# A change to a kernel

A Trainium2 kernel in Tile for eight cores. Each change is traced through the code before it is run; then its result is given, and at the end why.

## The inputs

From the reference program:

~~~python
kernel_name = 'mk_seq_preln_d1_jaxref_r8_59a183'
~~~

The reference program's inputs, by name, type and shape, before any split over the cores:

~~~text
L0_attn_x: bfloat16 [8, 512, 128]
L0_attn_qkv_w: bfloat16 [128, 16, 192]
L0_attn_qkv_b: bfloat16 [16, 192]
L0_attn_out_w: bfloat16 [16, 64, 128]
L0_attn_out_b: bfloat16 [128]
L0_ffn_Wqkv: bfloat16 [6, 128, 3072]
L0_ffn_q_scale: bfloat16 [6, 64]
L0_ffn_k_scale: bfloat16 [6, 64]
L0_ffn_Wo: bfloat16 [6, 1024, 128]
L0_ffn_ln_g: bfloat16 [6, 128]
L0_ffn_ln_b: bfloat16 [6, 128]
L0_ffn_W1: bfloat16 [6, 128, 682]
L0_ffn_b1: bfloat16 [6, 682]
L0_ffn_W2: bfloat16 [6, 341, 128]
L0_ffn_b2: bfloat16 [6, 128]
~~~

## The kernel

This version passes the check below. Lines that stand in the diff are not repeated here, as marked.

~~~python
import numpy as np
import ml_dtypes
from concourse import mybir
import concourse.bass as bass
A = mybir.AluOpType
F = mybir.ActivationFunctionType
BF = mybir.dt.bfloat16
F32 = mybir.dt.float32
NEG = -1.0e30
DEPTH = 6
EXPSET = "natural_log_exp_and_others"
def input_shard_spec():
    return {"L0_attn_x": (("core_a", "core_b", "hbm"), None, None)}
def _consts():
    half = np.arange(0, 64, 2, dtype=np.float64)
    inv_freq = 1.0 / 10000.0 ** (half / 64)
    base = (half + 0.4 * 64) / (1.4 * 64)
    def rot(pos, expo):
        m = np.zeros((64, 64))
        c, s = np.cos(pos * inv_freq), np.sin(pos * inv_freq)
        sc = base**expo
        i = np.arange(32)
        m[i, i] = c * sc
        m[i + 32, i] = -s * sc
        m[i + 32, i + 32] = c * sc
        m[i, i + 32] = s * sc
        return m
    rq = np.stack([rot(p, p / 16.0) for p in range(64)], 1)
    rk = np.stack([rot(p, -p / 16.0) for p in range(64)], 1)
    one = np.concatenate([rk, rq], 1)
    rope = np.zeros((128, 128, 128))
    rope[0:64, :, 0:64] = one
    rope[64:128, :, 64:128] = one
    rope = rope.reshape(128, -1)
    r64 = np.kron(np.eye(2), rot(-64, 4.0))
    ident = np.eye(128)
    p = np.arange(128)
    pk = p % 32
    c = np.arange(32)
    own = np.where(c[None] >= pk[:, None], 0.0, NEG)
    nxt = np.where(c[None] <= pk[:, None], 0.0, NEG)
# ... lines 42 to 61 stand in the diff
    for k, v in parts.items():
        offs[k] = (o, v.shape[1])
        o += v.shape[1]
        cols.append(v)
    b16 = ml_dtypes.bfloat16
    return np.concatenate(cols, 1).astype(b16), offs, rope.astype(b16), np.eye(128, dtype=np.float32)
def kernel(tc, ins, outs):
    nc = tc.nc
    mm = nc.tensor.matmul
    act = nc.scalar.activation
    V = nc.vector
    cst_np, offs, rope_np, idf_np = _consts()
    cst_d = nc.inline_tensor(cst_np, name="cst_tab")
    rope_d = nc.inline_tensor(rope_np, name="rope_tab")
    idf_d = nc.inline_tensor(idf_np, name="idf_tab")
    import contextlib
    with contextlib.ExitStack() as es:
        wp = es.enter_context(tc.sbuf_pool(name="wp", bufs=1))
        sm = es.enter_context(tc.sbuf_pool(name="sm", bufs=2))
        ps = es.enter_context(tc.psum_pool(name="ps", bufs=4))
        def pst(shape, H, dt=F32):
# ... lines 83 to 90 stand in the diff
        def C(k):
# ... lines 92 to 119 stand in the diff
            o += n
        for nm in ("L0_ffn_q_scale", "L0_ffn_k_scale"):
            for _ in range(2):
                nc.sync.dma_start(out=rows[:, o : o + 64], in_=ins[nm][:, :])
                o += 64
        idf = wp.tile([128, 128], F32, name="idf")
        nc.sync.dma_start(out=idf[:], in_=idf_d[:, :])
        ropes = wp.tile([128, 128, 128], BF, name="ropes")
        nc.sync.dma_start(out=ropes[:].rearrange("p a b -> p (a b)"), in_=rope_d[:, :])
        tset = nc.scalar.preload_act_table_set(EXPSET)
        epsc = wp.tile([128, 1], F32, name="epsc")
        V.memset(epsc[:], 1e-5)
# ... lines 132 to 137 stand in the diff
        cols = wp.tile([128, 11, 6], F32, name="cols")
        V.memset(cols[:], 0.0)
        for i, (o, n) in enumerate(segs):
            nc.tensor.transpose(pcols[0:n, i, 0:6], rows[0:6, o : o + n], ident[0:6, 0:6])
        for i, (o, n) in enumerate(segs):
            if n == 85:
                V.tensor_copy(cols[0:n, i, :], pcols[0:n, i, 0:6])
        for lo, hi in ((0, 2), (3, 5), (6, 11)):
            V.tensor_copy(cols[:, lo:hi, :], pcols[:, lo:hi, 0:6])
        pcol0 = pst([128, 3, 8], 1, BF)
        for c in range(3):
            nc.tensor.transpose(pcol0[:, c, :], b0r[:, c].rearrange("b t d -> b (t d)"), ident[0:8, 0:8])
        b0 = wp.tile([128, 3, 8], F32, name="b0")
        V.tensor_copy(b0[:], pcol0[:])
        b0v = wp.tile([128, 8], BF, name="b0v")
        V.tensor_copy(b0v[:], pcol0[:, 2, :])
        pob = bank(1)
        for b in range(8):
# ... lines 156 to 172 stand in the diff
            tc.add_manual_dep(later.ins, earlier.ins.name,
                              mybir.DependencyInfo(mybir.DependencyClass.NoSync, mybir.DependencyReason.SCHED_ONLY),
                              reason="row tiles of one PSUM bank")
        last_gelu = [None]
        def exp_tables():
            w = nc.scalar.preload_act_table_set(EXPSET)
            if last_gelu[0] is not None:
                nosync(w, last_gelu[0])
            return w
        def norm_av(pav, nh, h0, otile, rslot):
            V.reciprocal(rslot[:, h0 : h0 + nh], pav[:, 0:nh, 64])
            V.tensor_tensor(
                out=otile[:, h0 : h0 + nh, :], in0=pav[:, 0:nh, 0:64],
                in1=rslot[:, h0 : h0 + nh].unsqueeze(2).to_broadcast([128, nh, 64]), op=A.mult)
        HG = ((0, 6), (6, 5), (11, 5))
        def to_ot(otile, ot, off, H):
            pt = pst([128, 8, 128], H, BF)
            of = otile[:].rearrange("p h d -> p (h d)")
# ... lines 191 to 300 stand in the diff
            wo_l = sb.tile([128, 8, 128], BF, name="wo")
            nc.sync.dma_start(out=wo_l[:], in_=ins["L0_ffn_Wo"][l].rearrange("(b p) e -> p b e", p=128))
            w1_l = sb.tile([128, 682], BF, name="w1")
            nc.sync.dma_start(out=w1_l[:], in_=ins["L0_ffn_W1"][l])
# ... lines 305 to 312 stand in the diff
            b1p = sb.tile([128, 6], F32, name="b1p")
            for i in range(6):
                o, n = segs[i]
                mm(pb1[0:n, i : i + 1], lhsT=w1_l[:, o : o + n], rhs=lnb[:], start=True, stop=True, skip_group_check=True)
# ... lines 317 to 330 stand in the diff
                for i in range(4):
                    pp = pst([128, 2, 256], H)
                    for j in range(2):
                        o = 1024 * w + 256 * i + 128 * j
                        mm(pp[:, j], lhsT=wqkv[l][:, o : o + 128], rhs=xsv, start=True, stop=True)
                    act(sq[:, 2 * i : 2 * i + 2, :], pp[:], F.Square)
                    dst, sc = qk[w][:, 2 * i : 2 * i + 2, :], cols[:, 9 + w, l : l + 1]
                    if i == 3:
                        act(dst, pp[:], F.Copy, scale=sc)
                    else:
                        V.tensor_scalar(out=dst, in0=pp[:], scalar1=sc, scalar2=None, op0=A.mult)
                    yield 0.66
            for w in (1, 0):
                sq = sqs[w]
                pss = bank(H)
                for i in range(8):
                    for g in range(4):
                        mm(pss[32 * g : 32 * g + 32, 0:64], lhsT=C("sel")[:, 32 * i : 32 * i + 32],
                           rhs=sq[:, i, 64 * g : 64 * g + 64], start=(i == 0), stop=(i == 7),
                           tile_position=(0, 32 * g), skip_group_check=True)
                rn = sb.tile([128, 64], F32, name=f"rn{w}_{H}", bufs=1)
                V.tensor_scalar(out=rn[:], in0=pss[:, 0:64], scalar1=1e-24, scalar2=None, op0=A.max)
# ... lines 353 to 358 stand in the diff
                    pp = bank(H)
                    mm(pp[:], lhsT=xs[:, 1 + 128 * tb : 129 + 128 * tb],
                       rhs=wqkv[l][:, 2048 + 512 * hv : 2048 + 512 * hv + 512], start=True, stop=True)
                    act(va[tb][:, 8 * hv : 8 * hv + 8, 0:64], pp[:].rearrange("p (h d) -> p h d", d=64), F.Copy)
                    yield 0.48
                nc.sync.dma_start(out=vs[tb][32:128], in_=va[tb][0:96])
                if tb:
                    nc.sync.dma_start(out=vs[tb][0:32], in_=va[tb - 1][96:128])
            qa = sb.tile([128, 8, 256], BF, name=f"qa_{H}", bufs=1)
            kh = kx[:, :, 4 * H : 4 * H + 4, :]
# ... lines 369 to 380 stand in the diff
                dv = kh[:, :, :, 32:96] if w == 1 else qa[:].rearrange("p b (m s) -> p b m s", s=64)
                pp = pst([128, 32, 16], H)
                for pi in range(16):
                    P = 16 * j + pi
                    mm(pp[:, :, pi], lhsT=ropes[:, 64 * (1 - w) + P, :], rhs=src[:, :, P], start=True, stop=True,
                       skip_group_check=True)
                V.tensor_tensor(out=dv[:, :, :, 16 * j : 16 * j + 16], in0=pp[:].rearrange("p (b m) s -> p b m s", m=4),
                                in1=rv[:, :, 16 * j : 16 * j + 16].rearrange("p (b m) s -> p b m s", m=4), op=A.mult)
            for g in range(4):
                bcast(1, g)
                yield 0.48
            for j in range(4):
                rope(1, j)
                bcast(0, j)
                yield 0.6
            rope(0, 0)
            yield 0.6
            nch = 4 - H
            for i in range(2):
                pp = pst([128, 4, 4, 32], H)
                mm(pp[:, :, 0:nch, :], lhsT=C("r64"), rhs=kh[:, 4 * i : 4 * i + 4, 0:nch, 64:96], start=True, stop=True)
                act(kx[:, 4 * i : 4 * i + 4, 4 * H + 1 : 4 * H + 1 + nch, 0:32], pp[:, :, 0:nch, :], F.Copy)
                yield 0.48
                rope(0, 1 + i)
                yield 0.6
            rope(0, 3)
            yield 0.6
            pt_ = []
            for kb in range(2):
                pr = sb.tile([128, 2, 8, 64], BF, name=f"pr{kb}_{H}", bufs=1)
# ... lines 411 to 418 stand in the diff
                        c0, r1 = 32 * (g % 2), 64 * (g // 2)
                        for hh in range(2):
                            r = 64 * hh
# ... lines 422 to 427 stand in the diff
            HS[l, H] = pt_
        def back(l, H):
# ... lines 430 to 439 stand in the diff
                P, tb = pt_[kb], 2 * H + kb
                pavs = []
                for h0, nh in HG:
                    pav = pst([128, 6, 65], H)
                    pavs.append(pav)
                    for hi in range(nh):
                        h = h0 + hi
                        for g in range(4):
                            c0, r = 32 * (g % 2), 64 * (g // 2)
                            vv = va if g % 2 else vs
                            mm(pav[32 * g : 32 * g + 32, hi, :], lhsT=P[r : r + 64, h % 2, h // 2, c0 : c0 + 32],
                               rhs=vv[tb][r : r + 64, h, 0:65], start=(hi == 0), stop=True,
                               tile_position=(r, 32 * g), skip_group_check=True)
                yield 0.8
                for (h0, nh), pav in zip(HG, pavs):
                    norm_av(pav, nh, h0, ob, rall[:, l, 2 * H + kb])
                    yield 0.8
                to_ot(ob, ot, 128 * kb, H)
                yield 1.5
            py = bank(H)
            for b in range(8):
                mm(py[:, 0:256], lhsT=wo_l[:, b, :], rhs=ot[:, b, :], start=(b == 0), stop=(b == 7))
            ys = xsb[l % 2]
            V.tensor_tensor(out=ys[64:128, 2 + t0 : 258 + t0], in0=py[64:128, 0:256], in1=xr[64:128, t0 : t0 + 256], op=A.add)
            V.tensor_tensor(out=ys[0:64, 1 + t0 : 257 + t0], in0=py[0:64, 0:256], in1=xr[0:64, t0 : t0 + 256], op=A.add)
            V.tensor_tensor(out=x2[:, t0 : t0 + 256], in0=py[:, 0:256], in1=xr[:, t0 : t0 + 256], op=A.add)
            yield 1.8
            ysv = ys[:, 1 + t0 : 1 + t0 + 256]
            pm = bank(H)
            mm(pm[:, 0:256], lhsT=C("cent"), rhs=ysv, start=True, stop=True)
            xq = sb.tile([128, 256], BF, name=f"xq_{H}", bufs=1)
            act(xq[:], pm[:, 0:256], F.Square)
            pv = bank(H)
            mm(pv[:, 0:256], lhsT=C("ones"), rhs=xq[:], start=True, stop=True)
            rs = sb.tile([128, 256], F32, name=f"rs_{H}", bufs=1)
            act(rs[:], pv[:, 0:256], F.Ln, bias=epsc[:])
            rsb = sb.tile([128, 256], F32, name=f"rsb_{H}", bufs=1)
            act(rsb[:], rs[:], F.Exp, scale=-0.5)
            yield 1.8
            xg = sb.tile([128, 256], BF, name=f"xg_{H}", bufs=1)
            V.tensor_tensor(out=xg[:], in0=pm[:, 0:256], in1=rsb[:], op=A.mult)
            yield 0.6
            hs = []
            for c in range(3):
                pg = bank(H)
                for j, i in ((0, 3 + c), (1, c)):
                    o, n = segs[i]
                    mm(pg[0:n, 256 * j : 256 * j + 256], lhsT=w1g[:, o : o + n], rhs=xg[:], start=True, stop=True,
                       skip_group_check=True)
                gl = sb.tile([128, 256], BF, name=f"gl_{H}", bufs=3)
                hc = sb.tile([128, 256], BF, name=f"hc{c}_{H}", bufs=1)
                last_gelu[0] = act(gl[0:n, :], pg[0:n, 0:256], F.Gelu, bias=b1p[0:n, 3 + c : 4 + c])
                V.scalar_tensor_tensor(out=hc[0:n, :], in0=pg[0:n, 256:512], scalar=b1p[0:n, c : c + 1], in1=gl[0:n, :],
                                       op0=A.add, op1=A.mult)
                hs.append((hc, n))
            tsets[l, H] = exp_tables()
            po = bank(H)
            for c, (hc, n) in enumerate(hs):
                mm(po[:, 0:256], lhsT=w2_l[0:n, c, :], rhs=hc[0:n, :], start=(c == 0), stop=(c == 2))
            if l + 1 < DEPTH:
                xn_ = xsa[(l + 1) % 2]
                for lo in (64, 0):
                    o = 1 + lo // 64 + t0
                    V.scalar_tensor_tensor(out=xn_[lo : lo + 64, o : o + 256], in0=po[lo : lo + 64, 0:256],
                                           scalar=cols[lo : lo + 64, 8, l : l + 1],
# ... lines 505 to 512 stand in the diff
                try:
# ... lines 514 to 531 stand in the diff
        V.tensor_tensor(out=mine[:], in0=pf[:], in1=x1[:].rearrange("p a b -> p (a b)"), op=A.add)
        with tc.collective(replica_groups=[list(range(8))], shared_outs=[every[:]], sems=1) as cc:
            (recv,) = cc.sems
            cc.remote_dma_broadcast_einops(every[:], mine[:], remote_sem=recv, repeat="R p f -> S p R f")
            cc.wait_inc(recv, 16, acquire=[every[:]])
        for r in range(8):
            nc.sync.dma_start(out=outs[0][r].rearrange("(b p) e -> p b e", p=128),
                              in_=every[:, r, :].rearrange("p (b e) -> p b e", e=128))
~~~

## The check

Each version is built for the chip and then run in the instruction-level simulator with its race detector on. The run must end, and the outputs must be finite and agree with the reference within bounds. A version can fail by a data race, a semaphore race, a deadlock, NaN or inf, wrong values, a read of memory that it has not written, or a refusal by the build. The simulator fills memory that was never written with NaN and refuses most reads of bytes that still belong to an earlier tile. Tile gives a tile its slot at its first write; tiles of one tag take their slots in the order in which the code first writes them, while other ready work may be reordered; a deadlock over slots is found when the kernel is built.

## Change 1, to the kernel above

~~~diff
--- before.py
+++ after.py
@@ -42,20 +42,19 @@
     m64 = np.tile(np.where((p % 64 < 32)[:, None], nxt, own), (1, 2))
     m64z = m64.copy()
     m64z[0:32, 0:32] = NEG
-    mask8 = np.tile(m64, (1, 8))
-    maskz = np.tile(m64z, (1, 8))
     mask0 = np.where(p[None] >= p[:, None], 0.0, NEG)
     sel = np.zeros((128, 8, 32))
-    selt = np.zeros((128, 4, 8, 128))
+    selt = np.zeros((128, 8, 128))
+    gm = (p[:, None] // 32 == np.arange(4)[None]) * 1.0
     for i in range(8):
         for hh in range(2):
             h = 2 * i + hh
             sel[64 * hh : 64 * hh + 64, i, h] = 1.0
             for g in range(4):
-                selt[32 * g + h, g, i, 64 * hh : 64 * hh + 64] = 1.0
+                selt[32 * g + h, i, 64 * hh : 64 * hh + 64] = 1.0
     ones = np.full((128, 128), 1.0 / 128)
     parts = dict(
-        ident=ident, mask0=mask0, ones=ones, cent=np.eye(128) - ones, r64=r64, mask8=mask8, maskz=maskz,
+        ident=ident, mask0=mask0, ones=ones, cent=np.eye(128) - ones, r64=r64, m64=m64, m64z=m64z, gm=gm,
         sel=sel.reshape(128, -1), selt=selt.reshape(128, -1),
     )
     offs, cols, o = {}, [], 0
@@ -83,8 +82,7 @@
             return ps.tile(shape, dt, name=f"p{H}", tag=f"p{H}")
         def bank(H):
             return pst([128, 512], H)
-        l0_cm = tc.sbuf_pool(name="l0", bufs=1)
-        l0 = l0_cm.__enter__()
+        sb = es.enter_context(tc.sbuf_pool(name="sb", bufs=2))
         x_tok = wp.tile([128, 4, 128], BF, name="x_tok")
         nc.sync.dma_start(out=x_tok[:], in_=ins["L0_attn_x"].rearrange("o (b p) e -> p (o b) e", p=128))
         cst = wp.tile([128, cst_np.shape[1]], BF, name="cst")
@@ -92,28 +90,32 @@
             o, n = offs[k]
             return cst[:, o : o + n]
         ident = C("ident")
-        w0 = l0.tile([128, 3, 1024], BF, name="w0")
-        def load_w0(c):
-            nc.sync.dma_start(out=w0[:, c].rearrange("p (h d) -> p h d", d=64),
+        def load_w0(w0, c):
+            nc.sync.dma_start(out=w0[:, 1024 * c : 1024 * c + 1024].rearrange("p (h d) -> p h d", d=64),
                               in_=ins["L0_attn_qkv_w"][:, :, 64 * c : 64 * c + 64])
-        b0r = l0.tile([8, 3, 2, 64], BF, name="b0r")
-        load_w0(0)
+        def load_wo0(wo0):
+            nc.sync.dma_start(
+                out=wo0[:], in_=ins["L0_attn_out_w"].rearrange("(b t) d e -> (t d) b e", t=2)
+            )
+        w0 = sb.tile([128, 3072], BF, name="wqkv")
+        b0r_ = sb.tile([128, 8, 256], BF, name="sq0_0", bufs=1)
+        b0r = b0r_[0:8, 0:2].rearrange("p b t -> p (b t)")[:, 0:384].rearrange("p (c b d) -> p c b d", b=2, d=64)
+        load_w0(w0, 0)
         for c in range(3):
             nc.sync.dma_start(
                 out=b0r[:, c],
                 in_=ins["L0_attn_qkv_b"].rearrange("(b t) (c d) -> b c t d", t=2, c=3)[:, c],
             )
         nc.sync.dma_start(out=cst[:, 0:512], in_=cst_d[:, 0:512])
-        load_w0(1)
-        load_w0(2)
+        load_w0(w0, 1)
+        load_w0(w0, 2)
         nc.sync.dma_start(out=cst[:, 512:], in_=cst_d[:, 512:])
-        wo0 = l0.tile([128, 8, 128], BF, name="wo0")
-        nc.sync.dma_start(
-            out=wo0[:], in_=ins["L0_attn_out_w"].rearrange("(b t) d e -> (t d) b e", t=2)
-        )
-        ob_row = l0.tile([1, 128], BF, name="ob_row")
+        wo0 = sb.tile([128, 8, 128], BF, name="wo")
+        load_wo0(wo0)
+        ob_row = wp.tile([1, 128], BF, name="ob_row")
         nc.sync.dma_start(out=ob_row[:], in_=ins["L0_attn_out_b"].rearrange("(o e) -> o e", o=1))
-        rows = l0.tile([6, 682 + 3 * 128 + 4 * 64], BF, name="rows")
+        rows_ = sb.tile([128, 8, 256], BF, name="qk0_0", bufs=1)
+        rows = rows_[0:6].rearrange("p b t -> p (b t)")
         o = 0
         for nm, n in (("L0_ffn_b1", 682), ("L0_ffn_ln_g", 128), ("L0_ffn_ln_b", 128), ("L0_ffn_b2", 128)):
             nc.sync.dma_start(out=rows[:, o : o + n], in_=ins[nm][:, :])
@@ -132,6 +134,21 @@
         ones1 = wp.tile([1, 128], BF, name="ones1")
         V.memset(ones1[:], 1.0)
         rall = wp.tile([128, 7, 4, 16], F32, name="rall")
+        x1 = wp.tile([128, 4, 128], F32, name="x1")
+        xfin = wp.tile([128, 512], F32, name="xfin")
+        kx = wp.tile([128, 8, 8, 96], BF, name="kx")
+        nc.gpsimd.memset(kx[:, :, 0, 0:32], 0.0)
+        va = [wp.tile([128, 16, 66], BF, name=f"va{i}") for i in range(4)]
+        vs = [wp.tile([128, 16, 66], BF, name=f"vs{i}") for i in range(4)]
+        for t in va + vs:
+            nc.gpsimd.memset(t[:, :, 64:66], 1.0)
+        nc.gpsimd.memset(vs[0][0:32], 0.0)
+        def shift_bufs(nm):
+            t = wp.tile([128, 514], BF, name=nm)
+            nc.gpsimd.memset(t[64:128, 1:2], 0.0)
+            return t
+        xsa = [shift_bufs(f"xsa{i}") for i in range(2)]
+        xsb = [shift_bufs(f"xsb{i}") for i in range(2)]
         pcols = pst([128, 16, 8], 0, BF)
         segs = [(0, 128), (128, 128), (256, 85), (341, 128), (469, 128), (597, 85),
                 (682, 128), (810, 128), (938, 128), (1066, 128), (1194, 128)]
@@ -156,17 +173,17 @@
             mm(pob[0:1, 0:128], lhsT=b0v[:, b : b + 1], rhs=wo0[:, b, :], start=(b == 0), stop=(b == 7))
         obr = wp.tile([1, 128], BF, name="obr")
         V.tensor_tensor(out=obr[:], in0=pob[0:1, 0:128], in1=ob_row[:], op=A.add)
-        def ln_tok(src, dst, l):
+        def ln_tok(src, dst, nb):
             st = sm.tile([128, 4, 6], F32, name="ln_st")
             mv = sm.tile([128, 4, 2], F32, name="ln_mv")
-            for b in range(4):
+            for b in range(nb):
                 V.bn_stats(out=st[:, b, :], in_=src[:, b, :])
-            for b in range(4):
+            for b in range(nb):
                 V.bn_aggr(out=mv[:, b, :], in_=st[:, b, :])
             rs = sm.tile([128, 4], F32, name="ln_rs")
-            act(rs[:], mv[:, :, 1], F.Ln, bias=epsc[:])
-            act(rs[:], rs[:], F.Exp, scale=-0.5)
-            for b in range(4):
+            act(rs[:, 0:nb], mv[:, 0:nb, 1], F.Ln, bias=epsc[:])
+            act(rs[:, 0:nb], rs[:, 0:nb], F.Exp, scale=-0.5)
+            for b in range(nb):
                 V.tensor_scalar(out=dst[:, b, :], in0=src[:, b, :], scalar1=mv[:, b, 0:1], scalar2=rs[:, b : b + 1],
                                 op0=A.subtract, op1=A.mult)
         def nosync(later, earlier):
@@ -191,110 +208,118 @@
             for b in range(8):
                 nc.tensor.transpose(pt[:, b, :], of[:, 128 * b : 128 * b + 128], ident)
             V.tensor_copy(ot[:, :, off : off + 128], pt[:])
-        xn = sm.tile([128, 4, 128], BF, name="xn")
-        ln_tok(x_tok, xn, 0)
-        xnT = l0.tile([128, 512], BF, name="xnT")
-        ptx = pst([128, 4, 128], 0, BF)
-        for b in range(4):
-            nc.tensor.transpose(ptx[:, b, :], xn[:, b, :], ident)
-        V.tensor_copy(xnT[:], ptx[:].rearrange("p a b -> p (a b)"))
-        x1 = wp.tile([128, 4, 128], F32, name="x1")
-        qT = l0.tile([128, 8, 512], BF, name="qT")
-        kT = l0.tile([128, 8, 512], BF, name="kT")
-        v0 = l0.tile([128, 4, 16, 66], BF, name="v0")
-        V.memset(v0[:, :, :, 64:65], 1.0)
-        for b in range(8):
-            for c, dst in ((0, qT), (1, kT)):
+        def l0_qkv(b, w0, xnT, qk0, v0):
+            for c in range(2):
                 pp = bank(c)
-                mm(pp[:], lhsT=w0[:, c, 128 * b : 128 * b + 128], rhs=xnT[:], start=True, stop=True)
+                mm(pp[:], lhsT=w0[:, 1024 * c + 128 * b : 1024 * c + 128 * b + 128], rhs=xnT[:], start=True, stop=True)
+                dst = qk0[2 * c + b // 4][:, b % 4, :]
                 if c == 0:
-                    V.tensor_scalar(out=dst[:, b, :], in0=pp[:], scalar1=b0[:, c, b : b + 1], scalar2=None, op0=A.add)
+                    V.tensor_scalar(out=dst, in0=pp[:], scalar1=b0[:, c, b : b + 1], scalar2=None, op0=A.add)
                 else:
-                    act(dst[:, b, :], pp[:], F.Identity, bias=b0[:, c, b : b + 1])
-        for tb in range(4):
-            for hv in range(2):
-                pp = bank(hv)
-                mm(pp[:], lhsT=xnT[:, 128 * tb : 128 * tb + 128], rhs=w0[:, 2, 512 * hv : 512 * hv + 512],
+                    act(dst, pp[:], F.Identity, bias=b0[:, c, b : b + 1])
+            order = ((0, 0), (1, 0), (0, 1), (1, 1), (2, 0), (3, 0), (2, 1), (3, 1))
+            for tb, hv in (order[0:2] if b == 0 else order[b + 1 : b + 2]):
+                pp = bank(b % 2)
+                mm(pp[:], lhsT=xnT[:, 128 * tb : 128 * tb + 128], rhs=w0[:, 2048 + 512 * hv : 2560 + 512 * hv],
                    start=True, stop=True)
-                V.tensor_copy(v0[:, tb, 8 * hv : 8 * hv + 8, 0:64], pp[:].rearrange("p (h d) -> p h d", d=64))
-        o0 = [l0.tile([128, 16, 64], BF, name=f"o0_{b}") for b in range(4)]
-        PO = (0, 512, 896, 1152)
-        HG0 = ((0, 6), (6, 6), (12, 4))
-        for h0, nh in HG0:
-            p0 = l0.tile([128, 6, 1280], BF, name="p0", bufs=2)
-            for hp in range(nh // 2):
-                b = (h0 + 2 * hp) // 2
-                for kbs in ((0,), (1, 3), (2,)):
-                    pps = [bank(0), bank(1)]
-                    off = 0
-                    for n_, kb in enumerate(kbs):
-                        n = 512 - 128 * kb
+                V.tensor_copy(v0[tb][:, 8 * hv : 8 * hv + 8, 0:64], pp[:].rearrange("p (h d) -> p h d", d=64))
+        def l0_half(H, st, safe):
+            w0, wo0, xnT, qk0, v0 = st
+            T = (lambda i: i % 2) if H == 0 else (lambda i: 1)
+            banks = [[(0, 0, 2), (1, 1, 1)]] if H == 0 else [[(0, 2, 2), (1, 2, 2)], [(2, 2, 2), (3, 3, 1)]]
+            seg, off = {}, 0
+            for bk in banks:
+                for kb, q0, nq in bk:
+                    seg[kb] = (off, q0)
+                    off += 128 * nq
+            ncol = off
+            o0 = [sb.tile([128, 16, 64], BF, name=f"ob_{1 - H}", bufs=2) for _ in range(2)]
+            for b in range(8):
+                if H == 0:
+                    l0_qkv(b, w0, xnT, qk0, v0)
+                qT, kT = qk0[b // 4][:, b % 4], qk0[2 + b // 4][:, b % 4]
+                p0 = sb.tile([128, 2, 896], BF, name="p0", bufs=3)
+                sc = []
+                for bk in banks:
+                    pps = [bank(T(0)), bank(T(1))]
+                    for n_, (kb, q0, nq) in enumerate(bk):
+                        o = seg[kb][0] - seg[bk[0][0]][0]
                         for hh in range(2):
                             r = 64 * hh
-                            mm(pps[hh][:, off : off + n], lhsT=kT[r : r + 64, b, 128 * kb : 128 * kb + 128],
-                               rhs=qT[r : r + 64, b, 128 * kb : 512], start=(n_ == 0), stop=False,
+                            mm(pps[hh][:, o : o + 128 * nq], lhsT=kT[r : r + 64, 128 * kb : 128 * kb + 128],
+                               rhs=qT[r : r + 64, 128 * q0 : 128 * q0 + 128 * nq], start=(n_ == 0), stop=False,
                                tile_position=(r, 0), skip_group_check=True)
-                        off += n
                     for hh in range(2):
-                        off = 0
-                        for kb in kbs:
-                            mm(pps[hh][:, off : off + 128], lhsT=ident, rhs=C("mask0"), start=False, stop=True,
-                               skip_group_check=True)
-                            off += 512 - 128 * kb
+                        for kb, q0, nq in bk:
+                            if kb == q0:
+                                o = seg[kb][0] - seg[bk[0][0]][0]
+                                mm(pps[hh][:, o : o + 128], lhsT=ident, rhs=C("mask0"), start=False, stop=True,
+                                   skip_group_check=True)
+                    sc.append((pps, seg[bk[0][0]][0], sum(128 * x[2] for x in bk)))
+                if safe:
                     for hh in range(2):
-                        off = 0
-                        for kb in kbs:
-                            n = 512 - 128 * kb
-                            act(p0[:, 2 * hp + hh, PO[kb] : PO[kb] + n], pps[hh][:, off : off + n], F.Exp, scale=0.125)
-                            off += n
-            for qb in range(4):
-                pav = pst([128, 6, 65], qb % 2)
-                for hi in range(nh):
-                    for kb in range(qb + 1):
-                        o = PO[kb] + 128 * (qb - kb)
-                        mm(pav[:, hi, :], lhsT=p0[:, hi, o : o + 128], rhs=v0[:, kb, h0 + hi, 0:65],
-                           start=(hi == 0 and kb == 0), stop=(kb == qb), skip_group_check=True)
-                norm_av(pav, nh, h0, o0[qb], rall[:, 6, qb])
-        ot0 = l0.tile([128, 8, 512], BF, name="ot0")
-        for tb in range(4):
-            to_ot(o0[tb], ot0, 128 * tb, tb % 2)
-        py = bank(0)
-        for tb in range(4):
-            for b in range(8):
-                mm(py[:, 128 * tb : 128 * tb + 128], lhsT=ot0[:, b, 128 * tb : 128 * tb + 128], rhs=wo0[:, b, :],
-                   start=(b == 0), stop=False, skip_group_check=True)
-            mm(py[:, 128 * tb : 128 * tb + 128], lhsT=ones1[:], rhs=obr[:], start=False, stop=True,
-               skip_group_check=True)
-        V.tensor_tensor(out=x1[:].rearrange("p a b -> p (a b)"), in0=py[:], in1=x_tok[:].rearrange("p a b -> p (a b)"), op=A.add)
-        l0_cm.__exit__(None, None, None)
-        xn2 = sm.tile([128, 4, 128], BF, name="xn")
-        ln_tok(x1, xn2, 1)
-        ptx = pst([128, 4, 128], 0, BF)
-        for b in range(4):
-            nc.tensor.transpose(ptx[:, b, :], xn2[:, b, :], ident)
-        def shift_bufs(nm):
-            t = wp.tile([128, 514], BF, name=nm)
-            V.memset(t[64:128, 1:2], 0.0)
-            return t
-        kx = wp.tile([128, 8, 8, 96], BF, name="kx")
-        nc.gpsimd.memset(kx[:, :, 0, 0:32], 0.0)
-        va = [wp.tile([128, 16, 66], BF, name=f"va{i}") for i in range(4)]
-        vs = [wp.tile([128, 16, 66], BF, name=f"vs{i}") for i in range(4)]
-        for t in va:
-            nc.gpsimd.memset(t[:, :, 64:66], 1.0)
-        nc.gpsimd.memset(vs[0][0:32], 0.0)
-        xsa = [shift_bufs(f"xsa{i}") for i in range(2)]
-        xsb = [shift_bufs(f"xsb{i}") for i in range(2)]
-        xr = sm.tile([128, 512], F32, name="xr", tag="xr")
-        V.tensor_copy(xr[:], ptx[:].rearrange("p a b -> p (a b)"))
-        def shift(dst, src, t0, n):
-            act(dst[0:64, 1 + t0 : 1 + t0 + n], src[0:64, t0 : t0 + n], F.Copy)
-            nc.gpsimd.tensor_copy(dst[64:128, 2 + t0 : 2 + t0 + n], src[64:128, t0 : t0 + n])
-        for H in range(2):
-            shift(xsa[0], xr, 256 * H, 256)
-        sb = es.enter_context(tc.sbuf_pool(name="sb", bufs=2, reuse_waits="tile"))
-        LW, HS = {}, {}
-        XR = {-1: xr}
+                        ss = sm.tile([128, 896], BF, name="sf_s", bufs=1)
+                        for pps, o, n in sc:
+                            V.tensor_copy(ss[:, o : o + n], pps[hh][:, 0:n])
+                        for qb in range(2 * H, 2 * H + 2):
+                            pt = pst([128, 4, 128], 0, BF)
+                            for kb in range(qb + 1):
+                                o = seg[kb][0] + 128 * (qb - seg[kb][1])
+                                nc.tensor.transpose(pt[:, kb, :], ss[:, o : o + 128], ident)
+                            m = sm.tile([128, 8], F32, name="sf_m", bufs=1)
+                            V.reduce_max(m[:, 0:1], pt[:, 0 : qb + 1].rearrange("p a b -> p (a b)"), axis=mybir.AxisListType.X)
+                            nb = sm.tile([128, 512], BF, name="sf_n", bufs=1)
+                            V.tensor_scalar(out=nb[:, 0:128], in0=m[:, 0:1].to_broadcast([128, 128]), scalar1=-1.0,
+                                            scalar2=None, op0=A.mult)
+                            for kb in range(qb + 1):
+                                o = seg[kb][0] + 128 * (qb - seg[kb][1])
+                                pps, ob_, n = [x for x in sc if x[1] <= o < x[1] + x[2]][0]
+                                mm(pps[hh][:, o - ob_ : o - ob_ + 128], lhsT=nb[:, 0:128], rhs=ident, start=False, stop=True,
+                                   skip_group_check=True)
+                for pps, o, n in sc:
+                    for hh in range(2):
+                        act(p0[:, hh, o : o + n], pps[hh][:, 0:n], F.Exp, scale=0.125)
+                yield 1.0
+                pav = pst([128, 2, 2, 65], T(b))
+                for i in range(2):
+                    qb = 2 * H + i
+                    for hh in range(2):
+                        for kb in range(qb + 1):
+                            o = seg[kb][0] + 128 * (qb - seg[kb][1])
+                            mm(pav[:, i, hh, :], lhsT=p0[:, hh, o : o + 128], rhs=v0[kb][:, 2 * b + hh, 0:65],
+                               start=(i + hh + kb == 0), stop=(kb == qb), skip_group_check=True)
+                for i in range(2):
+                    rs = rall[:, 6, 2 * H + i, 2 * b : 2 * b + 2]
+                    V.reciprocal(rs, pav[:, i, :, 64])
+                    V.tensor_tensor(out=o0[i][:, 2 * b : 2 * b + 2, :], in0=pav[:, i, :, 0:64],
+                                    in1=rs.unsqueeze(2).to_broadcast([128, 2, 64]), op=A.mult)
+                yield 1.0
+            ot0 = sb.tile([128, 8, 256], BF, name="qa_1", bufs=1)
+            for i in range(2):
+                to_ot(o0[i], ot0, 128 * i, T(i))
+            yield 1.0
+            py = bank(1)
+            for i in range(2):
+                for b in range(8):
+                    mm(py[:, 128 * i : 128 * i + 128], lhsT=ot0[:, b, 128 * i : 128 * i + 128], rhs=wo0[:, b, :],
+                       start=(b == 0), stop=False, skip_group_check=True)
+                mm(py[:, 128 * i : 128 * i + 128], lhsT=ones1[:], rhs=obr[:], start=False, stop=True,
+                   skip_group_check=True)
+            xh = x1[:, 2 * H : 2 * H + 2]
+            V.tensor_tensor(out=xh.rearrange("p a b -> p (a b)"), in0=py[:, 0:256],
+                            in1=x_tok[:, 2 * H : 2 * H + 2].rearrange("p a b -> p (a b)"), op=A.add)
+            xn2 = sm.tile([128, 2, 128], BF, name="xn2", bufs=1)
+            ln_tok(xh, xn2, 2)
+            yield 1.0
+            ptx = pst([128, 2, 128], 1, BF)
+            for i in range(2):
+                nc.tensor.transpose(ptx[:, i, :], xn2[:, i, :], ident)
+            pf = ptx[:].rearrange("p a b -> p (a b)")
+            t0 = 256 * H
+            V.tensor_copy(xsa[0][64:128, 2 + t0 : 258 + t0], pf[64:128])
+            act(xsa[0][0:64, 1 + t0 : 257 + t0], pf[0:64], F.Copy)
+            V.tensor_copy(XR[-1][:, t0 : t0 + 256], pf)
+        LW, HS, XR, X2, tsets = {}, {}, {}, {}, {}
         def setup(l):
             wq = sb.tile([128, 3072], BF, name="wqkv")
             nc.sync.dma_start(out=wq[:], in_=ins["L0_ffn_Wqkv"][l])
@@ -305,8 +330,6 @@
             w2_l = sb.tile([128, 3, 128], BF, name="w2")
             nc.sync.dma_start(out=w2_l[:, 0:2, :], in_=ins["L0_ffn_W2"][l][0:256].rearrange("(b p) e -> p b e", p=128))
             nc.sync.dma_start(out=w2_l[0:85, 2, :], in_=ins["L0_ffn_W2"][l][256:341])
-            w1g = sb.tile([128, 682], BF, name="w1g")
-            V.tensor_scalar(out=w1g[:], in0=w1_l[:], scalar1=cols[:, 6, l : l + 1], scalar2=None, op0=A.mult)
             lnb = sb.tile([128, 1], BF, name="lnb")
             V.tensor_copy(lnb[:], cols[:, 7, l : l + 1])
             pb1 = bank(1)
@@ -317,14 +340,15 @@
             for i in range(6):
                 n = segs[i][1]
                 V.tensor_tensor(out=b1p[0:n, i : i + 1], in0=pb1[0:n, i : i + 1], in1=cols[0:n, i, l : l + 1], op=A.add)
-            LW[l] = (wq, wo_l, w1_l, w2_l, w1g, b1p)
-        def front(l, H):
+            V.tensor_scalar(out=w1_l[:], in0=w1_l[:], scalar1=cols[:, 6, l : l + 1], scalar2=None, op0=A.mult)
+            LW[l] = (wq, wo_l, w1_l, w2_l, w1_l, b1p)
+        def front(l, H, safe):
             wqkv = {l: LW[l][0]}
-            tset = tsets.get((l - 1, H), tset0)
+            tset = tsets.get((l - 1, H), tset0[0])
             xs = xsa[l % 2]
             t0 = 256 * H
             xsv = xs[:, 1 + t0 : 1 + t0 + 256]
-            qk, rnb, sqs, rnh = [None, None], [None, None], [None, None], [None, None]
+            qk, rnb, sqs, rnh, rnx = ([None, None] for _ in range(5))
             for w in (1, 0):
                 qk[w] = sb.tile([128, 8, 256], BF, name=f"qk{w}_{H}", bufs=1)
                 sq = sqs[w] = sb.tile([128, 8, 256], BF, name=f"sq{w}_{H}", bufs=1)
@@ -353,6 +377,9 @@
                 nosync(act(rn[:], rn[:], F.Ln), tset)
                 rnh[w] = sb.tile([128, 64], BF, name=f"rnh{w}_{H}", bufs=1)
                 act(rnh[w][:], rn[:], F.Exp, scale=-0.5)
+                rnx[w] = sb.tile([128, 4, 64], BF, name=f"rnx{w}_{H}", bufs=1)
+                V.tensor_tensor(out=rnx[w][:], in0=rnh[w][:].unsqueeze(1).to_broadcast([128, 4, 64]),
+                                in1=C("gm").unsqueeze(2).to_broadcast([128, 4, 64]), op=A.mult)
                 yield 0.9
             for tb in range(2 * H, 2 * H + 2):
                 for hv in range(2):
@@ -369,12 +396,12 @@
             for w in (1, 0):
                 rnb[w] = sb.tile([128, 8, 256], BF, name=f"rnb{w}", tag=f"sq{w}_{H}", bufs=1)
             def bcast(w, g):
-                pp = pst([128, 8, 64], H)
-                for b in range(8):
-                    o = 128 * (8 * g + b)
-                    mm(pp[:, b], lhsT=C("selt")[:, o : o + 128], rhs=rnh[w][:], start=True, stop=True,
-                       skip_group_check=True)
-                act(rnb[w][:, :, 64 * g : 64 * g + 64], pp[:], F.Copy)
+                pp = pst([128, 2, 256], H)
+                for j in range(2):
+                    b = 2 * g + j
+                    mm(pp[:, j], lhsT=C("selt")[:, 128 * b : 128 * b + 128], rhs=rnx[w][:].rearrange("p g s -> p (g s)"),
+                       start=True, stop=True, skip_group_check=True)
+                act(rnb[w][:, 2 * g : 2 * g + 2, :], pp[:], F.Copy)
             def rope(w, j):
                 src = qk[w][:].rearrange("p b (m s) -> p (b m) s", s=64)
                 rv = rnb[w][:].rearrange("p b (m s) -> p (b m) s", s=64)
@@ -411,8 +438,8 @@
                 pt_.append(pr)
                 pps = [pst([128, 8, 64], H), pst([128, 8, 64], H)]
                 for hh in range(2):
-                    mm(pps[hh][:].rearrange("p a b -> p (a b)"), lhsT=ident, rhs=C("maskz" if H + kb == 0 else "mask8"),
-                       start=True, stop=False, skip_group_check=True)
+                    mk = C("m64z" if H + kb == 0 else "m64").unsqueeze(1).to_broadcast([128, 8, 64])
+                    mm(pps[hh][:], lhsT=ident, rhs=mk, start=True, stop=False, skip_group_check=True)
                 for b in range(8):
                     for g in range(4):
                         w = 4 * kb + g
@@ -422,6 +449,22 @@
                             mm(pps[hh][r1 : r1 + 64, b, c0 : c0 + 32], lhsT=kh[r : r + 64, b, w // 2, c0 : c0 + 64],
                                rhs=qa[r : r + 64, b, 32 * w : 32 * w + 32], start=False, stop=True,
                                tile_position=(r, r1), skip_group_check=True)
+                if safe:
+                    for hh in range(2):
+                        pf = pps[hh][:].rearrange("p a b -> p (a b)")
+                        ss = sm.tile([128, 896], BF, name="sf_s", bufs=1)
+                        V.tensor_copy(ss[:, 0:512], pf)
+                        pt = pst([128, 4, 128], H, BF)
+                        for c in range(4):
+                            nc.tensor.transpose(pt[:, c, :], ss[:, 128 * c : 128 * c + 128], ident)
+                        m = sm.tile([128, 8], F32, name="sf_m", bufs=1)
+                        V.reduce_max(m[:], pt[:].rearrange("p c (h s) -> p (c h) s", s=64), axis=mybir.AxisListType.X)
+                        nb = sm.tile([128, 512], BF, name="sf_n", bufs=1)
+                        V.tensor_scalar(out=nb[:].rearrange("p (c s) -> p c s", s=64),
+                                        in0=m[:].unsqueeze(2).to_broadcast([128, 8, 64]), scalar1=-1.0, scalar2=None, op0=A.mult)
+                        for c in range(4):
+                            mm(pf[:, 128 * c : 128 * c + 128], lhsT=nb[:, 128 * c : 128 * c + 128], rhs=ident,
+                               start=False, stop=True, skip_group_check=True)
                 for hh in range(2):
                     act(pr[:, hh], pps[hh][:], F.Exp, scale=8.0)
                 yield 1.2
@@ -430,10 +473,11 @@
             _, wo_l, w1_l, w2_l, w1g, b1p = LW[l]
             t0 = 256 * H
             pt_ = HS[l, H]
+            if H == 0 and l + 1 < DEPTH:
+                XR[l] = sm.tile([128, 512], F32, name="xr", tag="xr")
             if H == 0:
-                XR[l] = sm.tile([128, 512], F32, name="xr", tag="xr")
                 X2[l] = sm.tile([128, 512], F32, name="x2", tag="x2")
-            xr, xr_n, x2 = XR[l - 1], XR[l], X2[l]
+            xr, xr_n, x2 = XR[l - 1], (XR[l] if l + 1 < DEPTH else xfin), X2[l]
             ot = sb.tile([128, 8, 256], BF, name=f"ot_{H}", tag=f"sq0_{H}", bufs=1)
             for kb in range(2):
                 ob = sb.tile([128, 16, 64], BF, name=f"ob_{H}", bufs=2)
@@ -505,8 +549,7 @@
                                            in1=x2[lo : lo + 64, t0 : t0 + 256], op0=A.add, op1=A.add)
             V.scalar_tensor_tensor(out=xr_n[:, t0 : t0 + 256], in0=po[:, 0:256], scalar=cols[:, 8, l : l + 1],
                                    in1=x2[:, t0 : t0 + 256], op0=A.add, op1=A.add)
-        tset0, tsets, X2 = tset, {}, {}
-        def merge(gens):
+        def merge(*gens):
             live = [[0.0, i, g] for i, g in enumerate(gens)]
             while live:
                 e = min(live)
@@ -514,18 +557,44 @@
                     e[0] += next(e[2])
                 except StopIteration:
                     live.remove(e)
-        setup(0)
-        merge([front(0, 0)])
-        for l in range(DEPTH):
-            merge([back(l, 0), front(l, 1)])
-            if l + 1 < DEPTH:
-                setup(l + 1)
-                merge([back(l, 1), front(l + 1, 0)])
+        tset0 = [tset]
+        def network(safe):
+            if safe:
+                w0_ = sb.tile([128, 3072], BF, name="wqkv")
+                for c in range(3):
+                    load_w0(w0_, c)
+                wo0_ = sb.tile([128, 8, 128], BF, name="wo")
+                load_wo0(wo0_)
+                tset0[0] = nc.scalar.preload_act_table_set(EXPSET)
+                tsets.clear()
+                last_gelu[0] = None
             else:
-                merge([back(l, 1)])
-        xr = XR[DEPTH - 1]
-        mine = wp.tile([128, 512], BF, name="mine")
-        every = sb.tile([128, 8, 512], BF, name="every", tag="every", bufs=1)
+                w0_, wo0_ = w0, wo0
+            xn = sm.tile([128, 4, 128], BF, name="xn", bufs=1)
+            ln_tok(x_tok, xn, 4)
+            xnT = sb.tile([128, 512], BF, name="xnT", bufs=1)
+            ptx = pst([128, 4, 128], 0, BF)
+            for b in range(4):
+                nc.tensor.transpose(ptx[:, b, :], xn[:, b, :], ident)
+            V.tensor_copy(xnT[:], ptx[:].rearrange("p a b -> p (a b)"))
+            qk0 = [sb.tile([128, 8, 256], BF, name=f"{n}_1", bufs=1)[:].rearrange("p (b c) t -> p b (c t)", c=2)
+                   for n in ("qk0", "qk1", "sq0", "sq1")]
+            st = (w0_, wo0_, xnT, qk0, [va[2], va[3], vs[2], vs[3]])
+            XR[-1] = sm.tile([128, 512], F32, name="xr", tag="xr")
+            merge(l0_half(0, st, safe))
+            setup(0)
+            merge(l0_half(1, st, safe), front(0, 0, safe))
+            for l in range(DEPTH):
+                merge(back(l, 0), front(l, 1, safe))
+                if l + 1 < DEPTH:
+                    setup(l + 1)
+                    merge(back(l, 1), front(l + 1, 0, safe))
+                else:
+                    merge(back(l, 1))
+        network(False)
+        xr = xfin
+        mine = sb.tile([128, 512], BF, name="xnT", bufs=1)
+        every = wp.tile([128, 8, 512], BF, name="every")
         pf = bank(0)
         for tb in range(4):
             nc.tensor.transpose(pf[:, 128 * tb : 128 * tb + 128], xr[:, 128 * tb : 128 * tb + 128], idf[:])
~~~

### Trace

1. Hunks in order.
- Constants: `mask8`/`maskz` become `m64`/`m64z` (64 columns); `selt` shrinks to (128, 8, 128); `gm` (4 columns) is new.
- Pools: `l0` goes and `sb` opens early, without `reuse_waits`. `w0`, `b0r`, `wo0` and `rows` take tags `wqkv`, `sq0_0`, `wo` and `qk0_0`.
- `x1`, `xfin`, `kx`, `va`, `vs`, `xsa` and `xsb` move early into `wp`, with GpSimd memsets.
- `ln_tok` takes `nb`. Layer 0 becomes `l0_qkv` plus generator `l0_half(H)`, with tags `ob_{1-H}`, `p0`, `qa_1`, `p0`/`p1` PSUM.
- `setup` scales `w1_l` in place.
- `front`: `rnx`, a new `bcast`, a broadcast mask operand, and a `safe` branch.
- `back`: the last layer writes `xfin`. `merge` takes varargs, `network(False)` drives all, `mine` uses tag `xnT`, and `every` moves to `wp`.

2. Constants. Columns: 5·128 + 64 + 64 + 4 + 256 + 1024 = 2052, or 4104 bytes. `ident, mask0, ones, cent` still fill columns 0:512, and the second DMA loads the rest. All bytes are written.

3. Does it fit? Bytes per partition in `wp`: x_tok 1024, cst 4104, idf 512, ropes 32768, epsc 4, ones1 256, rall 1792, x1+xfin 4096, kx 12288, va+vs 8·2112 = 16896, four shift buffers 4112, small ones (ob_row, cols, b0, b0v, obr) 888, every 8192: 86932. `sm`: 288 + 1024 + 512 + 8192 = 10016. `sb`: weights 20700, eight qk/sq tiles 32768, rn/rnh/rnx 3584, qa 8192, pr 8192, ob 8192, xq/rs/rsb/xg 6144, gl+hc 6144, p0 3·3584 = 10752, xnT 1024: 105692. The total is 202640 against the about 208 KiB the Trainium skill's SBUF page gives as usable. About 10 KiB remain; unseen lines add only what they did before. The `sf_*` tiles exist only under `safe`.

4. Borrowed startup tiles. `b0r_[0:8, 0:2]` flattens to 512 columns, cut to 384 = 3·2·64, so `b0r[:, c]` is [8,2,64]. `rows_[0:6]` flattens to 2048 columns and needs 682+384+256 = 1322. Both are last read by the transposes before `network`; `front(0, 0)` writes the next tiles of `qk0_0` and `sq0_0` afterwards. No later read of an old tile remains.

5. `l0_qkv` indices. The four `qk0` views are [128,4,512]. Writes go to `qk0[2 * c + b // 4][:, b % 4, :]`, reads to `qk0[b // 4]` and `qk0[2 + b // 4]`: for b=5, q is view 1 row 1 and k is view 3 row 1, matching. V order: b=0 does (0,0),(1,0); b=1 (0,1); b=2 (1,1); b=3 (2,0); b=6 (3,1); b=7 is an empty slice. In half 0, b=0 reads heads 0,1 of token blocks 0,1, which are ready; b=4 reads heads 8,9 from hv=1, ready since b=2. Half 1 starts after all eight.

6. Do `va[2], va[3], vs[2], vs[3]` survive as `v0` while `front(0, 0)` runs beside half 1? That front has `tb` in 0,1 and writes only `va[0..1]`, `vs[0..1]`. Column 64, read by `0:65`, is one from the loop `for t in va + vs`. `vs[0][0:32]` is zeroed after that loop, and `if tb` keeps it zero. `front(0, 1)` overwrites blocks 2,3 only after the merge, and Tile orders the write after the reads.

7. Scores, half 0: kb0 at 0:256, kb1 at 256:384. Half 1: bank one has kb0 and kb1 at 0:512, bank two kb2 at 0:256 and kb3 at 256:384, total 896. Diagonal masks fire where `kb == q0`: (0,0) and (1,1), then (2,2) and (3,3). For qb=3, kb=2: o = 512 + 128 = 640, the second query block of kb2. For kb=3: o = 768. Correct. The two row tiles `(r, 0)` write different banks `pps[0]`, `pps[1]`, so the collision that the Trainium skill's PSUM page gives for different row tiles of one tiling mode in one bank × quadrant does not arise between them.

8. Is the accumulation flag right in `pav`? `start=(i + hh + kb == 0)` fires once, clearing the bank over all four quadrants. Each other 65-column group finds clear bits, overwrites on kb=0, then adds. 260 fp32 columns fit a bank. In `py`, i=1's start comes after i=0 has finished its ones/obr term, and clears bits rather than data.

9. Can PSUM slots lock? Half 1 takes four `p1` banks for one b; each is freed by its own Exp, which depends on no fifth bank. `pav` comes later in tag order and needs one freed slot. `front(0, 0)` uses only `p0`, and half 1 only `p1` (`T` returns 1). `setup(0)` borrows `p1` between merges and evacuates it. No cycle.

10. SBUF slots. `wqkv`: w0, layer 0, then layer 1 after both halves; w0's last read is in half 0. `wo`: likewise, `wo0` is last read in half 1, before `setup(1)`. `ob_1` serves half 0 and `ob_0` half 1, with `back(0, …)` afterwards. `qa_1` serves half 0, half 1, then `front(0, 1)`. `xr`: -1 and 0 live, 1 first written in `back(1, 0)`, after `back(0, 1)` read -1. All rotations end before reuse.

11. Half-tail writes. `xsa[0]` partitions 64:128 get 2:258 then 258:514, column 1 from the memset; partitions 0:64 get 1:257 and 257:513. `front(0, 0)` reads 1:257, all written by half 0 and that memset. VectorE and ScalarE both read the `ptx` bank; the PSUM page makes simultaneous reads a collision, but Tile serializes two engines on one bank. `xr` is fp32 and filled in two halves.

12. `bcast`. `rnx[p,g,s] = rnh[p,s]·[p//32 == g]`. For b, column (g,s) sums rows 32g'+h of `selt`; only g'=g survives, giving head h's norm at 64g+s, the old value. Unused rows hold about 1e12 from the 1e-24 floor, finite, times zero. Four calls cover b 0..7, and each rope of w follows all four `bcast` of w. The PSUM tile is exactly 512 fp32.

13. Mask operand: `m64` with a zero step over 8 repeats is the former `np.tile(m64, (1, 8))`, a free-dimension step on the moving operand. Shapes agree at [128,8,64].

14. In-place `w1_l`: the b1p matmuls read the unscaled weights first, and Tile holds the write for them. The VectorE page warns of partial overlap in 2-port modes; here input and output coincide exactly, so no element is read after another's write. `back` reads the same bf16 values as former `w1g`.

15. Names and tail. `tset0`, `XR`, `tsets` and `last_gelu` are bound before `network(False)`; all `merge` calls pass generators. `back(5, H)` fills both halves of `xfin`, then the fp32 transposes read it. `mine` follows `xnT`, dead since half 0. `every` has its own `wp` bytes, so a peer's early write meets no other tile.

16. No fault found. The riskiest new access is `v0` living in the value buffers beside `front(0, 0)`, closed by `for tb in range(2 * H, 2 * H + 2)`. Residual risk lies in the space total and in slot handling with the early `sb` pool. The forecast is a pass.

Verdict before the run: it passes the check (chance of passing: 82 in 100).

### Result

The version passed the check.

## Why change 1 passed

A near version read memory that it had not written, or went out of bounds:

~~~text
concourse.bass_interp.WorkerFailure: Worker process crashed during simulation: 1 (exit code 1), 2 (exit code 1), 3 (exit code 1), 4 (exit code 1), 5 (exit code 1), 6 (exit code 1), 7 (exit code 1), 8 (exit code 1)
Worker 1 raised RuntimeError: Attempt to read data for sbuf tensor va3_149 (id: 24) accessed memory that's partially uninitialized
(The other workers' errors are in this exception's `raised`, and on stderr.)
~~~

From that version to this one:

~~~diff
--- before.py
+++ after.py
@@ -218,9 +218,10 @@
                 else:
                     act(dst, pp[:], F.Identity, bias=b0[:, c, b : b + 1])
-            tb, hv = b // 2, b % 2
-            pp = bank(b % 2)
-            mm(pp[:], lhsT=xnT[:, 128 * tb : 128 * tb + 128], rhs=w0[:, 2048 + 512 * hv : 2560 + 512 * hv],
-               start=True, stop=True)
-            V.tensor_copy(v0[tb][:, 8 * hv : 8 * hv + 8, 0:64], pp[:].rearrange("p (h d) -> p h d", d=64))
+            order = ((0, 0), (1, 0), (0, 1), (1, 1), (2, 0), (3, 0), (2, 1), (3, 1))
+            for tb, hv in (order[0:2] if b == 0 else order[b + 1 : b + 2]):
+                pp = bank(b % 2)
+                mm(pp[:], lhsT=xnT[:, 128 * tb : 128 * tb + 128], rhs=w0[:, 2048 + 512 * hv : 2560 + 512 * hv],
+                   start=True, stop=True)
+                V.tensor_copy(v0[tb][:, 8 * hv : 8 * hv + 8, 0:64], pp[:].rearrange("p (h d) -> p h d", d=64))
         def l0_half(H, st, safe):
             w0, wo0, xnT, qk0, v0 = st
@@ -594,5 +595,4 @@
         xr = xfin
         mine = sb.tile([128, 512], BF, name="xnT", bufs=1)
-        every_ = [sb.tile([128, 8, 256], BF, name=f"{n}_0", bufs=1) for n in ("qk0", "qk1")]
         every = wp.tile([128, 8, 512], BF, name="every")
         pf = bank(0)
~~~

The change interleaves the layer-0 value projection with attention. In `l0_half(0, ...)` each `b` runs `l0_qkv` and then reads `v0[kb][:, 2 * b + hh, 0:65]` for `kb` 0 and 1. Both blocks must therefore hold the heads of this `b` before its `pav` matmuls are issued. Tile orders a read after writes already in the code; it cannot supply a write that comes later.

The line `order = ((0, 0), (1, 0), (0, 1), (1, 1), ...)`, with `order[0:2] if b == 0`, writes heads 0 to 7 of blocks 0 and 1 at b=0. It writes heads 8 to 15 by b=2, ahead of their first use at b=4. Blocks 2 and 3 are complete at b=6, before half 1 reads them.

The near version used `tb, hv = b // 2, b % 2`, so block 1 got nothing until b=2. Since `st` passes `[va[2], va[3], vs[2], vs[3]]`, block 1 is `va[3]`, the tensor `va3` in the message. The memset of columns 64:66 had run, which fits "partially uninitialized". The first such read in the code is the b=0 matmul with `qb` 1 and `kb` 1; b=1 reads the unwritten block 1 as well. The rule against unwritten reads comes from the check and the message; the cause comes from the code. The other differing line only dropped the unused `every_` tiles.

The trace in hindsight. Step 5 decided it: it listed the projection order by trip and matched it to the reads at b=0 and b=4, which is exactly what the near version broke. Step 16 named the stay of `v0` beside `front(0, 0)` as the riskiest access instead; that was another hazard on the same buffers, closed in step 6. The space total of step 3 recounts to 202640 bytes, but it assumed that unseen lines add nothing new. The pass settles its open doubt, and that of step 16, about space and about slots with the early `sb` pool. It settles nothing about the chip; the `safe` branches were not run.

To carry over. When a producer loop is merged trip by trip into its consumer, list for the first trip and for each new group of heads which blocks the consumer reads, and check that each was written in an earlier trip, or in the same trip ahead of the read in the code.
